# A change to a kernel

A Trainium2 kernel in raw Bass. Each change is traced through the code before it is run; then its result is given, and at the end why.

## The inputs

The reference program's inputs, by name, type and shape:

~~~text
x: float32 [16, 64, 512]
ctx_4096: float32 [16, 64, 512]
pos_BxS2: int32 [16, 64]
mask_BxSxS2_ik0: int32 [16, 64, 64]
L0_attn_mask: int32 [512, 512]
L0_attn_weight: float32 [512, 512]
L0_attn_bias: float32 [512]
L0_xattn_Wq: float32 [512, 4096]
L0_xattn_Wk: float32 [512, 1024]
L0_xattn_Wv: float32 [512, 1024]
L0_xattn_Wo: float32 [4096, 512]
L0_ffn_A: float32 [4, 16, 512]
L0_ffn_B: float32 [4, 512, 16]
L0_ffn_Wr: float32 [4, 512]
~~~

## The kernel

This version passes the check below. Parts that the changes do not touch are left out, as marked.

~~~python
from contextlib import ExitStack
import numpy as np
import concourse.bass as bass
from concourse import mybir
F32 = mybir.dt.float32
F32R = mybir.dt.float32r
I32 = mybir.dt.int32
ALU = mybir.AluOpType
ACT = mybir.ActivationFunctionType
AX = mybir.AxisListType
P = 128
HALF = P // 2
BLK = 32
BANK = 512
# ... lines 15 to 19 left out
EXPERTS, RANK = 4, 16
ER = EXPERTS * RANK
# ... lines 22 to 25 left out
C_IDENT = 0
C_BLOCKS = C_IDENT + P
# ... lines 28 to 44 left out
def decoder_layer(nc, x, ctx_in, pos, smask, w_mask, w_attn, bias, wq, wk, wv, wo, lora_a, lora_b, w_router,
                  consts, out):
    B, S, E = x.shape
    TOK = B * S
    TILES = TOK // P
    CH = E // P
    UTOK = BANK
    UTILES = UTOK // P
    UB = UTOK // S
# ... lines 54 to 56 left out
    UNITS = TOK // UTOK
    ROWS = BANK // BLK
    assert (B, S, E, UNITS, CH, GROUP) == (16, 64, 512, 2, 4, 4)
# ... lines 60 to 66 left out
    with ExitStack() as stack:
        def sb(name, shape, dt=F32):
            return stack.enter_context(nc.sbuf_tensor(name, shape, dt))
        def sem(name):
            return stack.enter_context(nc.semaphore(name))
        bank = [stack.enter_context(nc.psum_tensor(f"bank{i}", [P, BANK], F32)) for i in range(8)]
        QK, SC, TR, WO = bank[0:2], bank[2:4], bank[4:6], bank[6:8]
        RING = [*WO, *QK]
        CTX_T = [*TR, *QK, *WO, *TR]
        W_T = [*TR, *WO]
        SMALL_T = TR
# ... lines 78 to 80 left out
        FFN_GT = RING[0:2]
        FFN_Y = [RING[2], RING[3], SC[0], SC[1], RING[0], TR[0], TR[1], RING[2]]
        with ExitStack() as shared:
            k_rot, late_f32 = (shared.enter_context(nc.sbuf_tensor(n, shape, F32)) for n, shape in (
                ("k_rot", [P, KV_HEADS, TOK]), ("late_f32", [P, 10 * BANK])))
        k_split = sb("k_split", [P, KV_HEADS, TOK], F32R)
        late = sb("late", [P, 10 * BANK], F32R)
        con = sb("con", [P, C_END])
        ident = con[:, C_IDENT:C_BLOCKS]
        xnT_hi = sb("xnT_hi", [P, CH, TOK], F32R)
        xnT_lo = sb("xnT_lo", [P, CH, TOK], F32R)
        xacc = sb("xacc", [P, TILES, E])
# ... lines 93 to 100 left out
        mid_hi = sb("mid_hi", [P, GROUP * UTOK], F32R)
        mid_lo = sb("mid_lo", [P, GROUP * UTOK], F32R)
# ... lines 103 to 106 left out
        raw = sb("raw", [P, TILES, E])
        wq_raw, wo_raw = raw[:, 0:CH, :], raw[:, CH:2 * CH, :]
        norm1, norm2 = raw[:, 0:2, :], raw[:, CH:CH + 2, :]
        bias_bc = raw[:, CH + 2, :]
        b_rows = raw[:, CH + 2, 0:CH * ER].rearrange("p (c r) -> p c r", c=CH)
        ar_rows = raw[0:ER + EXPERTS, CH + 3, :]
        q_mem = sb("q_mem", [P, GROUP * UTOK])
        wk_raw = q_mem[:, 0:CH * PW].rearrange("p (c n) -> p c n", c=CH)
        wv_raw = q_mem[:, CH * PW:2 * CH * PW].rearrange("p (c n) -> p c n", c=CH)
        w_rows = k_rot[:, 4:6, :].rearrange("p a (b n) -> p (a b) n", n=E)
        m_rows = k_rot[:, 6:8, :].rearrange("p a (b n) -> p (a b) n", n=E)
        k_now = k_rot[:, 0, :]
        q_rot = (q_mem[:, :].rearrange("p (b h q) -> p b h q", b=UB, h=GROUP),
                 k_rot[:, 1:3, :].rearrange("p a (b h q) -> p (a b) h q", h=GROUP, q=S))
        ffn = k_rot[:, 1:5, :].rearrange("p a (b n) -> p (a b) n", n=E)
        y_scaled, ffn_xT = ffn[:, 0:UTILES, :], ffn[:, UTILES:2 * UTILES, :]
        gated = k_rot[:, 6, 0:UTILES * ER].rearrange("p (i n) -> p i n", i=UTILES)
        rope_tmp = sb("rope_tmp", [P, 4, UTOK])
# ... lines 125 to 131 stand in the diff
        v_now = sb("v_now", [P, TILES, HEAD_DIM])
        wT_hi, wT_lo = (late[:, n * CH * E:(n + 1) * CH * E].rearrange("p (c n) -> p c n", c=CH) for n in range(2))
# ... lines 134 to 140 stand in the diff
            return tuple(m[:, 2 * k:2 * k + 2, t * UTOK:(t + 1) * UTOK] for m in (xnT_hi, xnT_lo))
        def w_part(a, k):
            return tuple(m[:, 2 * k:2 * k + 2, a * PW:(a + 1) * PW] for m in (wq_hi, wq_lo))
        def raw_part(a, k):
            return wq_raw[:, 2 * k:2 * k + 2, a * PW:(a + 1) * PW]
        def w_extra(n):
            return tuple(pair(k_split[:, n, i * BANK:(i + 1) * BANK]) for i in range(2))
        X_OF = {1: x_part(0, 0), 2: x_part(1, 0), 3: x_part(1, 1),
                4: (pair(k_split[:, 3, :]), pair(k_split[:, 4, :])),
                5: x_part(0, 1),
                6: (pair(late[:, 2 * BANK:4 * BANK]), pair(late[:, 4 * BANK:6 * BANK])),
                7: (pair(late[:, 6 * BANK:8 * BANK]), pair(late[:, 8 * BANK:10 * BANK]))}
        W_OF = {1: w_part(0, 0), 2: w_part(0, 1), 3: w_extra(5), 4: w_part(1, 1), 5: w_part(1, 0), 6: w_extra(6), 7: w_extra(7)}
        A11_RAW, A12_RAW, A21_RAW, A22_RAW = (raw_part(a, k) for a in range(2) for k in range(2))
        RAW_OF = {1: A11_RAW, 2: A12_RAW, 4: A22_RAW, 7: A11_RAW, 5: A21_RAW, 6: A22_RAW, 3: A12_RAW}
# ... lines 156 to 158 left out
        X6_F32, X7_F32 = pair(late_f32[:, 4 * BANK:6 * BANK]), pair(late_f32[:, 8 * BANK:10 * BANK])
        FIRST_FAST = 3
        FIRST_SUM = {n: pair(k_rot[:, n, BANK:2 * BANK]) for n in (5, 6, 7)}
        arT = sb("arT", [P, CH, ER + EXPERTS])
# ... lines 163 to 168 left out
        block_sum = sb("block_sum", [P, CH, E // SPARSE_BLOCK])
        block_on = sb("block_on", [P, CH, E // SPARSE_BLOCK])
# ... lines 171 to 184 left out
        a_stats = sb("a_stats", [ER + EXPERTS, 6])
        a_mean = sb("a_mean", [ER + EXPERTS, 2])
        d_ident, d_con, d_pos, d_mask, d_w, d_bias, d_cap, d_small = (sem(n) for n in (
            "d_ident", "d_con", "d_pos", "d_mask", "d_w", "d_bias", "d_cap", "d_small"))
        d_ctx = [sem(f"d_ctx{i}") for i in range(TILES)]
        d_x = [sem(f"d_x{i}") for i in range(TILES)]
        d_wk, d_wv, d_wq, d_v, d_k = (sem(n) for n in ("d_wk", "d_wv", "d_wq", "d_v", "d_k"))
        d_wo = [sem(f"d_wo{i}") for i in range(2)]
        d_stored = [sem(f"d_stored{i}") for i in range(2)]
        d_out = sem("d_out")
        d_kept = [sem(f"d_kept{i}") for i in range(2)]
        c11_filled, c21_filled, t1_filled = sem("c11_filled"), sem("c21_filled"), sem("t1_filled")
        w_summed, w_rounded, w_ready = sem("w_summed"), sem("w_rounded"), sem("w_ready")
        x_joined, x_summed, x_rounded, x_ready = (sem(n) for n in ("x_joined", "x_summed", "x_rounded", "x_ready"))
        m1_kept, u_kept = sem("m1_kept"), sem("u_kept")
        c11_added, t1_added = sem("c11_added"), sem("t1_added")
        qk_filled, qk_act, qk_dve = sem("qk_filled"), sem("qk_act"), sem("qk_dve")
        block_filled, block_copied = sem("block_filled"), sem("block_copied")
        v_filled, v_copied = sem("v_filled"), sem("v_copied")
        tr_filled, tr_act, tr_dve = sem("tr_filled"), sem("tr_act"), sem("tr_dve")
        wo_filled, x_added = sem("wo_filled"), sem("x_added")
        scores_ready, pT_ready = sem("scores_ready"), sem("pT_ready")
        o_filled, o_hi, o_lo = sem("o_filled"), sem("o_hi"), sem("o_lo")
        wk_hi_done, wk_split, wv_hi_done, wv_split = (sem(n) for n in ("wk_hi_done", "wk_split", "wv_hi_done", "wv_split"))
        wq_hi_done, wq_split, wo_hi_done, wo_split = (sem(n) for n in ("wq_hi_done", "wq_split", "wo_hi_done", "wo_split"))
# ... lines 210 to 216 stand in the diff
        biased = sem("biased")
        rope_sin, rotated = sem("rope_sin"), sem("rotated")
        s_turned, capped, maxed, max_moved, max_full, shift_done = (sem(n) for n in (
# ... lines 220 to 228 stand in the diff
        QK_K = UNITS
        QK_Q = QK_K + KV_HEADS * UNITS
        ADDED_1 = TILES
        LAST = KV_HEADS * UNITS - 1
        def norm1_index(p):
            return 0 if isinstance(p, int) and p == 0 else 2 * p - 1
        def norm2_index(p):
            return 2 * PAIRS - 1 if isinstance(p, int) and p == PAIRS - 1 else 2 * p + 2
        def v_bank(v):
            return SC[v % 2][:, :].rearrange("p (t g d) -> p t g d", t=2, g=2)
        def late_v_stage(v):
            return raw[:, TILES - 4 + v, :]
        def v_stage(v):
            return turned[:, v % 2, :].rearrange("p (g t d) -> p t g d", t=2, g=2)
        def ring(t, n):
# ... lines 244 to 269 left out
        def wait_summed(engine, i, g):
            engine.wait_ge(w_summed, 4 * (g - FIRST_FAST) + SUM_PLACE[i])
        def wait_rounded(engine, i, g):
            engine.wait_ge(w_rounded, weight_count(i, g))
        def wait_ready(engine, i, g):
            engine.wait_ge(w_ready, weight_count(i, g))
        def u_count(i, g, j):
            return 4 * (g - FIRST_FAST) + {6: 0, 7: 2}[i] + j + 1
        def t1_count(i, g, j):
            return 4 * (g - FIRST_FAST) + {5: 0, 3: 2}[i] + j + 1
        def o_bank(t, r, par):
            return TR[par] if r else ring(t, par)
        def o_rows(b):
            return b[:, :].rearrange("p (i h q) -> p i h q", i=2, h=GROUP)
        def o_view(m, r, par):
            v = m.rearrange("p h (r i par q) -> p r par i h q", r=2, i=2, par=2)
# ... lines 286 to 291 stand in the diff
        @block.sync
        def _(sp):
            def load_ctx(n):
                sp.dma_start(raw[:, n, :], ctx_rows[n * P:(n + 1) * P, :]).then_inc(d_ctx[n], 16)
            def load_x(n):
                sp.dma_start(xacc[:, n, :], x_rows[n * P:(n + 1) * P, :]).then_inc(d_x[n], 16)
            def load_pair(dst, src, p, done):
                sp.dma_start(dst, src.rearrange("(c k) n -> k c n", k=P)[:, :, bass.ds(p * PW, PW)]).then_inc(done, 16)
            def load_wq(g):
                sp.dma_start(wq_raw, wq.rearrange("(c k) n -> k c n", k=P)[:, :, bass.ds(g * HW, HW)]).then_inc(d_wq, 16)
            def load_wo(g, part):
                heads = slice(2 * part, 2 * part + 2)
                sp.dma_start(wo_raw[:, heads, :],
                             wo[bass.ds(g * HW, HW), :].rearrange("(h d) n -> d h n", d=P)[:, heads, :]).then_inc(d_wo[part], 16)
            sp.dma_start(ident, consts[:, C_IDENT:C_BLOCKS]).then_inc(d_ident, 16)
            for n in range(TILES):
# ... lines 308 to 332 left out
            sp.dma_start(bias_bc, bias.unsqueeze(0).broadcast_to([P, E])).then_inc(d_bias, 16)
# ... lines 334 to 342 left out
            mask_blocks = smask.rearrange("(n par) (i q) (kh k) -> par kh i q n k", par=2, i=2, kh=2)
# ... lines 344 to 365 left out
            sp.dma_start(ar_rows[0:ER, :], lora_a.rearrange("e r k -> (e r) k")).then_inc(d_small, 16)
            sp.dma_start(ar_rows[ER:ER + EXPERTS, :], w_router).then_inc(d_small, 16)
# ... lines 368 to 423 left out
            for n in range(TILES):
                sp.wait_ge(f_added if n < UTILES else f_out, n % UTILES + 1)
# ... lines 426 to 428 left out
        def _(pe):
# ... lines 430 to 433 left out
            def transpose_tile(dst, rows, n=CH):
                for c in range(n):
                    t = pe.transpose(dst[:, c * P:(c + 1) * P], rows[:, c * P:(c + 1) * P], ident)
                return t
            def project_v(p, v, tiles=(0, 1), first=False):
                if 0 in tiles and (not isinstance(p, int) or 4 * p + v >= 2):
                    pe.wait_ge(v_copied, 4 * p + v - 1)
                for j in tiles:
                    tile = 2 * v + j
                    tok = slice(tile * P, (tile + 1) * P)
# ... lines 444 to 473 left out
            pe.matmul(WO[0][:, 0:CH * (E // SPARSE_BLOCK)], con[:, C_BLOCKS:C_IOTA],
                      block_sum[:, :, :].rearrange("p c b -> p (c b)"), start=True, stop=True).then_inc(block_filled, 1)
            def transpose_w(c):
                pe.wait_ge(w_masked, 1)
                for r in range(CH):
                    m = pe.transpose(W_T[c][:, r * P:(r + 1) * P], w_rows[:, r, c * P:(c + 1) * P], ident)
                m.then_inc(tr_filled, 1)
            def transpose_small():
                pe.wait_ge(a_step, 3)
                pe.wait_ge(d_small, 16 * (2 + CH))
                pe.wait_ge(tr_dve, TR_SETUP + 4 * PAIRS)
                for c in range(CH):
                    m = pe.transpose(SMALL_T[0][:, c * P:c * P + ER + EXPERTS], ar_rows[:, c * P:(c + 1) * P],
                                     con[0:ER + EXPERTS, 0:ER + EXPERTS])
                m.then_inc(small_turned, 1)
                for c in range(CH):
                    m = pe.transpose(SMALL_T[1][0:ER, c * P:(c + 1) * P], b_rows[:, c, :], ident)
                m.then_inc(small_turned, 1)
            def project_k_tile(p, h, t, by_head=False):
                n, b = (2 * t + h, h) if by_head else (2 * h + t, t)
                pe.wait_ge(qk_dve, QK_K + 4 * p + n - 1)
                tok = slice(t * UTOK, (t + 1) * UTOK)
                col = slice(h * HEAD_DIM, (h + 1) * HEAD_DIM)
# ... lines 497 to 511 left out
            def linear(p, j):
                pe.wait_ge(tr_dve, TR_SETUP + 4 * p + j + 1)
                hi, lo = xn1T_hi, xn1T_lo
                for c in range(CH):
                    cols = slice(c * P, (c + 1) * P)
                    m = mm3(WO[j][:, :], (hi[:, cols], lo[:, cols]),
# ... lines 518 to 557 left out
            def late_v(v):
                pe.wait_ge(shift_done, v - 1)
                for j in range(2):
                    tok = slice((2 * v + j) * P, (2 * v + j + 1) * P)
# ... lines 562 to 565 left out
            def project_q(u, t, h, new_wq=None):
                tok = slice(t * UTOK, (t + 1) * UTOK)
                col = slice(h * HEAD_DIM, (h + 1) * HEAD_DIM)
                for c in range(CH):
                    if new_wq is not None and h == 0:
                        pe.wait_ge(wq_split, new_wq + c + 1)
                    m = mm3(q_bank(u, t, h)[:, :], (wq_hi[:, c, col], wq_lo[:, c, col]),
                            (xnT_hi[:, c, tok], xnT_lo[:, c, tok]), c == 0, c == CH - 1)
                m.then_inc(qk_filled, 1)
            def next_q(u, t, h, new_wq=None):
                if h < 2:
                    pe.wait_ge(x_added, ADDED_1 + UTILES * (u - 2) + h + 3)
# ... lines 578 to 587 left out
            def scores(u, t):
# ... lines 589 to 591 left out
                for bp in range(UB // 2):
                    for par in range(2):
                        batch = 2 * bp + par
                        m = pe.matmul(SC[bp // 2][row_half(par), (bp % 2) * 256:(bp % 2 + 1) * 256],
                                      k_now[:, t * UTOK + batch * S:t * UTOK + (batch + 1) * S],
# ... lines 597 to 599 left out
            def times_v(g, u, t, tiles_out=2):
                pe.wait_ge(d_v, 16 * g + 16)
                if tiles_out:
                    pe.wait_ge(x_added, ADDED_1 + UTILES * (u - 1) + tiles_out)
                for r in range(2):
# ... lines 605 to 607 left out
                    for i in range(2):
                        for par in range(2):
                            cols = slice(i * 256, (i + 1) * 256)
                            m = pe.matmul(o_bank(t, r, par)[:, cols], v_now[row_half(par), t * UTILES + 2 * r + i, :],
                                          pT[row_half(par), r, cols], start=True, stop=True)
                    m.then_inc(o_filled, 1)
            def project_out(u, i, dst):
                w_hi, w_lo = (wq_hi, wq_lo) if isinstance(u, int) and u >= LAST - 1 else (wo_hi, wo_lo)
                pe.wait_ge(o_lo, 4 * u + 2 * (i // 2) + 2)
                tok = slice(i * P, (i + 1) * P)
# ... lines 618 to 633 left out
            for h in range(GROUP):
                if h < 2:
                    pe.wait_ge(qk_dve, QK_Q - 1 + h)
                else:
                    pe.wait_ge(x_added, ADDED_1 - 3 + h)
# ... lines 639 to 648 left out
            def multiply(i, j, dst, first=True, last=True):
                (w_hi, w_lo), (x_hi, x_lo) = W_OF[i], X_OF[i]
                col = slice(j * P, (j + 1) * P)
# ... lines 652 to 664 left out
            def odd_unit(g, last=False):
                u = 2 * g + 1
                pe.wait_ge(c11_added, fast_count(g + 1, 1))
                pe.wait_ge(x_added, ADDED_1 + UTILES * (u - 2) + 3)
# ... lines 669 to 705 left out
            def last_even_unit(g):
                u = 2 * g + 2
                pe.wait_ge(x_added, ADDED_1 + UTILES * (u - 2) + 2)
# ... lines 709 to 717 left out
            def even_unit(g):
# ... lines 719 to 722 left out
                for j in range(2):
                    pe.wait_ge(x_added, ADDED_1 + UTILES * (u - 2) + (4 if j else 1))
# ... lines 725 to 757 left out
            for i in range(2, UTILES):
                pe.wait_ge(x_added, ADDED_1 + UTILES * 3 + i - 1)
# ... lines 760 to 767 left out
            def ffn_transpose(*tiles):
                for n in tiles:
                    if n < 2:
                        pe.wait_ge(s_turned, 2 * LAST + 2)
                    pe.wait_ge(x_added, ADDED_1 + UTILES * (LAST - 1) + n + 1)
                    if n >= 2:
                        pe.wait_ge(tr_act, TR_STAGE1 + n - 1)
                    transpose_tile(FFN_X[n % 2], xacc[:, n, :]).then_inc(tr_filled, 1)
            def ffn_down(*tiles):
                for n in tiles:
                    if n == 0:
                        pe.wait_ge(o_lo, 4 * LAST + 4)
                    pe.wait_ge(tr_act, TR_STAGE1 + n + 1)
                    j = n % UTILES
                    for c in range(CH):
                        m = pe.matmul(FFN_MG[n // UTILES][:, j * P:j * P + ER + EXPERTS],
                                      ffn_xT[:, j, c * P:(c + 1) * P], arT[:, c, :], start=(c == 0), stop=(c == CH - 1))
# ... lines 785 to 806 stand in the diff
                project_out(LAST, i, LAST_OUT[i])
            pe.wait_ge(x_added, ADDED_1 + UTILES * (LAST - 3) + 4)
            times_v(KV_HEADS - 1, LAST - 1, 0, tiles_out=0)
            pe.wait_ge(x_added, ADDED_1 + UTILES * (LAST - 2) + 4)
            scores(LAST, 1)
            for i in range(UTILES):
                output_tile(KV_HEADS - 1, LAST - 1, 0, i)
            ffn_transpose(0, 1)
            times_v(KV_HEADS - 1, LAST, 1)
            ffn_transpose(2, 3)
            last_out(0)
            last_out(1)
            last_out(2)
            last_out(3)
            ffn_down(0, 1, 2, 3)
            ffn_transpose(4, 5)
# ... lines 823 to 830 left out
        def _(act):
            def copy(dst, src):
                return act.activation(dst, src, ACT.Copy)
# ... lines 834 to 839 left out
            def swap_halves(use, src):
# ... lines 841 to 843 left out
                copy(swapped[0:HALF, b, :], src[HALF:P, :])
                copy(swapped[HALF:P, b, :], src[0:HALF, :]).then_inc(qk_act, 1)
            def copy_v(p, v):
# ... lines 847 to 849 left out
                copy(v_stage(v), v_bank(v)).then_inc(v_copied, 1)
            def ctx_hi(n):
                act.wait_ge(tr_filled, n + 1)
                copy(tok_tile(ctxT_hi, n), bank_chunks(CTX_T[n])).then_inc(tr_act, 1)
            def cosines(t):
                act.wait_ge(qk_filled, t + 1)
                tok = slice(t * UTOK, (t + 1) * UTOK)
                copy(cosT[0:HALF, tok], QK[t][0:HALF, :])
                copy(cosT[HALF:P, tok], QK[t][0:HALF, :]).then_inc(qk_act, 1)
# ... lines 859 to 861 left out
            for c in range(CH):
                copy(wv_hi[:, c, :], wv_raw[:, c, :]).then_inc(wv0_hi_done, 1)
            copy_v(0, 0)
            act.wait_ge(d_con, 32)
            copy(table_hi, table).then_inc(table_hi_done, 1)
            copy_v(0, 1)
            act.wait_ge(d_wk, 16)
            copy(wk_hi, wk_raw).then_inc(wk_hi_done, 1)
            copy_v(0, 2)
            cosines(0)
            cosines(1)
            act.wait_ge(block_filled, 1)
            copy(block_on[:, :, :].rearrange("p c b -> p (c b)"), WO[0][:, 0:CH * (E // SPARSE_BLOCK)]).then_inc(block_copied, 1)
            copy_v(0, 3)
            def weight_hi(c):
                act.wait_ge(tr_filled, TR_W + c + 1)
                copy(wT_hi[:, c, :], W_T[c][:, :]).then_inc(tr_act, 1)
            def small_weights():
                act.wait_ge(small_turned, 1)
# ... lines 881 to 887 stand in the diff
                    act.wait_ge(wo_filled, 2 * p + 1)
                copy(xn1T_hi, TR[j][:, :]).then_inc(tr_act, 1)
            def round_wk(p):
                act.wait_ge(d_wk, 16 * p + 16)
                act.wait_ge(qk_filled, QK_K + 4 * p)
                copy(wk_hi, wk_raw).then_inc(wk_hi_done, 1)
            def second_norm_hi(p):
                for j in range(2):
                    act.wait_ge(tr_filled, TR_SETUP + 4 * p + 2 + j + 1)
                    copy(tok_tile(xnT_hi, 2 * p + j), bank_chunks(TR[j])).then_inc(tr_act, 1)
            def swap_k(p, h):
                for t in range(UNITS):
                    swap_halves((QK_K + 4 * p, 2 * h + t), QK[t])
            def late_copy_v(v):
                act.wait_ge(v_filled, 4 * (PAIRS - 1) + v + 1)
                copy(late_v_stage(v).rearrange("p (g t d) -> p t g d", t=2, g=2),
                     TR[v % 2][:, :].rearrange("p (t g d) -> p t g d", t=2, g=2)).then_inc(v_copied, 1)
            def round_wv(p):
                act.wait_ge(d_wv, 16 * p + 16)
                copy(wv_hi, wv_raw).then_inc(wv_hi_done, 1)
# ... lines 908 to 939 left out
            def round_wq(g):
                act.wait_ge(d_wq, 16 * g + 16)
                act.wait_ge(qk_filled, QK_Q - 2 if isinstance(g, int) and g == 0 else QK_Q + 2 * GROUP * g)
                for c in range(CH):
                    copy(wq_hi[:, c, :], wq_raw[:, c, :]).then_inc(wq_hi_done, 1)
            def round_wo(g):
                act.wait_ge(wo_filled, TILES * (g + 1))
                for h in range(GROUP):
                    if h % 2 == 0:
                        act.wait_ge(d_wo[h // 2], 16 * g + 16)
                    copy(wo_hi[:, h, :], wo_raw[:, h, :]).then_inc(wo_hi_done, 1)
            def swap_q(u, t, h):
                swap_halves((QK_Q + GROUP * u, h), q_bank(u, t, h))
            def shift_halves(dst, src, j):
                part = slice(0, 2) if j is None else slice(j, j + 1)
                for quad in range(P // BLK):
                    other = quad ^ 1
                    c = copy(dst[quad * BLK:(quad + 1) * BLK, part, :], src[other * BLK:(other + 1) * BLK, part, :])
# ... lines 958 to 968 left out
            def output_hi(u, t, *halves):
                for r in halves or range(2):
                    act.wait_ge(o_filled, 2 * u + r + 1)
                    for par in range(2):
                        copy(o_view(oT_hi, r, par), o_rows(o_bank(t, r, par))).then_inc(o_hi, 1)
# ... lines 974 to 1008 left out
            def round_weight(i, g):
# ... lines 1010 to 1017 left out
                copy(W_OF[i][0], weight_sum(i, g)).then_inc(w_rounded, 1)
            def round_x(i, src, done, n):
                act.wait_ge(done, n)
                copy(X_OF[i][0], src).then_inc(x_rounded, 1)
            def keep(i, g, j, dst, done):
                wait_filled(act, i, g, j)
                copy(dst, by_batch(RING[2 + j][:, :])).then_inc(done, 1)
# ... lines 1025 to 1030 left out
            def swap_sum(u, h, src, done, n):
# ... lines 1032 to 1035 left out
                copy(by_batch(swapped[0:HALF, b, :]), src[HALF:P])
                copy(by_batch(swapped[HALF:P, b, :]), src[0:HALF]).then_inc(qk_act, 1)
# ... lines 1038 to 1045 left out
            def round_wo_head(g, h):
# ... lines 1047 to 1050 left out
                copy(wo_hi[:, h, :], wo_raw[:, h, :]).then_inc(wo_hi_done, 1)
# ... lines 1052 to 1120 left out
                odd_unit(g)
                even_unit(g)
            odd_unit(KV_HEADS - 2, last=True)
            last_even_unit(KV_HEADS - 2)
            for n in range(2):
                act.wait_ge(d_wo[n], 16 * KV_HEADS)
            wait_filled(act, 5, KV_HEADS - 1, 1)
            for h in range(GROUP):
                copy(wq_hi[:, h, :], wo_raw[:, h, :]).then_inc(wo_hi_done, 1)
            output_hi(LAST - 1, 0)
            def ffn_copy_xT(*tiles):
                for n in tiles:
                    act.wait_ge(tr_filled, TR_STAGE1 + n + 1)
                    if n >= UTILES:
                        act.wait_ge(f_mg, n - UTILES + 1)
                    copy(ffn_xT[:, n % UTILES, :], FFN_X[n % 2][:, :]).then_inc(tr_act, 1)
# ... lines 1137 to 1147 stand in the diff
            for j in range(2):
                move_sum(LAST, j)
            ffn_copy_xT(0, 1)
            output_hi(LAST, 1)
            ffn_copy_xT(2, 3, 4, 5)
            ffn_exp(0)
            ffn_copy_xT(6, 7)
            def ffn_scale(n):
# ... lines 1156 to 1167 stand in the diff
            def tt(dst, a, b, op):
                return dve.tensor_tensor(dst, a, b, op)
            def tok_tile(m, n):
                return m[:, :, bass.ds(n * P, P)]
            def bank_chunks(b):
                return b[:, :].rearrange("p (c t) -> p c t", c=CH)
            def by_batch(a):
                return a.rearrange("p (b k) -> p b k", k=S)
            def lo_part(dst_lo, value, hi):
                return tt(dst_lo, value, hi.bitcast(F32), ALU.subtract)
            def carry_wait():
                dve.memset(tick[:, :], 0.0)
            def layernorm_stats(n, m, rows):
                carry_wait()
                for j in range(m):
                    dve.bn_stats(stats[:, j, :], rows(j)).then_inc(ln_stats, 1)
# ... lines 1184 to 1190 left out
            def layernorm_apply(n, m, rows, dst):
                for j in range(m):
                    dve.wait_ge(ln_rstd, n + j + 1)
                    dve.tensor_scalar(dst(j), rows(j), mean_var[:, j, 0:1], rstd[:, j, :],
                                      ALU.subtract, ALU.mult).then_inc(ln_out, 1)
            def layernorm_pair(pair, rows, dst):
                layernorm_stats(2 * pair, 2, rows)
                layernorm_apply(2 * pair, 2, rows, dst)
# ... lines 1199 to 1206 left out
            def ctx_lo(n):
                dve.wait_ge(tr_act, n + 1)
                lo_part(tok_tile(ctxT_lo, n), bank_chunks(CTX_T[n]), tok_tile(ctxT_hi, n)).then_inc(tr_dve, 1)
# ... lines 1210 to 1212 left out
            for c in range(CH):
                dve.wait_ge(wv0_hi_done, c + 1)
                lo_part(wv_lo[:, c, :], wv_raw[:, c, :], wv_hi[:, c, :]).then_inc(wv0_split, 1)
# ... lines 1216 to 1221 left out
            for t in range(UNITS):
                for c in range(MAX_POS // P):
                    limit, op = {0: (0.0, ALU.max), MAX_POS // P - 1: (float(MAX_POS - 1), ALU.min)}.get(c, (None, None))
                    number = con[:, C_IOTA + c:C_IOTA + c + 1]
                    dst, src = onehot[t][:, c, :], pos_f[:, t * UTOK:(t + 1) * UTOK]
# ... lines 1227 to 1231 left out
            lo_part(table_lo, table, table_hi).then_inc(table_split, 1)
# ... lines 1233 to 1235 left out
            def sines(t):
                dve.wait_ge(qk_act, t + 1)
                tok = slice(t * UTOK, (t + 1) * UTOK)
# ... lines 1239 to 1247 left out
            def weight_lo(c):
                dve.wait_ge(tr_act, TR_W + c + 1)
                lo_part(wT_lo[:, c, :], W_T[c][:, :], wT_hi[:, c, :]).then_inc(tr_dve, 1)
            def rope(use, src, dst, t):
                b = use_parity(use)
                n = use[0] + use[1] - QK_K
                tok = slice(t * UTOK, (t + 1) * UTOK)
# ... lines 1255 to 1260 left out
            def rope_k(p, h, t, by_head=False):
                n, b = (2 * t + h, h) if by_head else (2 * h + t, t)
                dst = k_rot[:, bass.ds(2 * p + h, 1), t * UTOK:(t + 1) * UTOK].rearrange("p o k -> p (o k)")
                rope((QK_K + 4 * p, n), QK[b], by_batch(dst), t)
            def first_norm_lo(p, j):
                dve.wait_ge(tr_act, TR_SETUP + 4 * p + j + 1)
                lo_part(xn1T_lo, TR[j][:, :], xn1T_hi).then_inc(tr_dve, 1)
            def second_norm_lo(p):
                for j in range(2):
                    dve.wait_ge(tr_act, TR_SETUP + 4 * p + 2 + j + 1)
                    lo_part(tok_tile(xnT_lo, 2 * p + j), bank_chunks(TR[j]), tok_tile(xnT_hi, 2 * p + j)).then_inc(tr_dve, 1)
            def add_linear(p, j):
                rows = x_rows_of(p)(j)
                dve.wait_ge(biased, 2 * p + j + 1)
                dve.wait_ge(wo_filled, 2 * p + j + 1)
                tt(rows, rows, WO[j][:, :], ALU.add).then_inc(x_added, 1)
            def second_norm_stats(p):
                dve.wait_ge(x_added, 2 * p + 2)
# ... lines 1279 to 1331 left out
            second_norm_apply(PAIRS - 1)
            dve.wait_ge(d_small, 16 * (2 + CH))
            dve.bn_stats(a_stats[:, :], ar_rows).then_inc(a_step, 1)
            dve.wait_ge(a_step, 1)
            dve.bn_aggr(a_mean[:, :], a_stats[:, :]).then_inc(a_step, 1)
            dve.wait_ge(a_step, 2)
            dve.tensor_scalar(ar_rows, ar_rows, a_mean[:, 0:1], None, ALU.subtract).then_inc(a_step, 1)
            def by_block(a):
                return a.rearrange("p (n k) -> p n k", k=BLK)
            def spread(a):
                return a.unsqueeze(2).broadcast_to([P, ROWS, BLK])
            def turn_scores(u, j):
                if not isinstance(u, int) or 0 < u != LAST - 1:
                    dve.wait_ge(o_lo, 4 * u)
                elif u:
                    dve.wait_ge(pT_ready, 2 * u)
# ... lines 1348 to 1354 stand in the diff
                dve.wait_ge(s_turned, 2 * u + j + 1)
                n = t * UTILES + 2 * j
                a = turned_bank(u, j)[:, :].rearrange("p (n h k) -> p n h k", n=2, h=GROUP)
                tt(a, a, cap[:, n:n + 2, :, :].rearrange("p n i k -> p n (i k)").unsqueeze(2)
                   .broadcast_to([P, 2, GROUP, S]), ALU.min).then_inc(capped, 1)
            def find_max(u, j):
                dve.wait_ge(capped, 2 * u + j + 1)
                dve.tensor_reduce(half_max[:, j, :], by_block(turned_bank(u, j)[:, :]), AX.X, ALU.max).then_inc(maxed, 1)
            def join_max(u, j=None):
                part, done, n = (slice(0, 2), 2, 2) if j is None else (slice(j, j + 1), j + 1, 1)
                dve.wait_ge(maxed, 2 * u + done)
                dve.wait_ge(max_moved, 2 * u + done)
                tt(row_max[:, part, :], half_max[:, part, :], other_max[:, part, :], ALU.max).then_inc(max_full, n)
            def shift(u, j):
                dve.wait_ge(max_full, 2 * u + j + 1)
                tt(by_block(turned[:, j, :]), by_block(turned_bank(u, j)[:, :]), spread(row_max[:, j, :]),
# ... lines 1371 to 1374 left out
            def join_sum(u, j=None):
                part, done, n = (slice(0, 2), 2, 2) if j is None else (slice(j, j + 1), j + 1, 1)
# ... lines 1377 to 1388 left out
            def output_lo(u, t, *halves):
                for r in halves or range(2):
                    for par in range(2):
                        dve.wait_ge(o_hi, 4 * u + 2 * r + par + 1)
                        lo_part(o_view(oT_lo, r, par), o_rows(o_bank(t, r, par)), o_view(oT_hi, r, par)).then_inc(o_lo, 1)
            def q_cos(u, t, h):
# ... lines 1395 to 1397 left out
                tt(cos_part[:, b, :], q_bank(u, t, h)[:, :], cosT[:, t * UTOK:(t + 1) * UTOK], ALU.mult).then_inc(qk_dve, 1)
# ... lines 1399 to 1406 left out
            def add_output(u, t, i, src):
                dve.wait_ge(wo_filled, TILES + UTILES * u + i + 1)
                rows = xacc[:, t * UTILES + i, :]
                tt(rows, rows, src[:, :], ALU.add).then_inc(x_added, 1)
# ... lines 1411 to 1443 left out
            def sum_cos(u, h, t, src):
# ... lines 1445 to 1447 left out
                tt(by_batch(cos_part[:, b, :]), src, by_batch(cosT[:, t * UTOK:(t + 1) * UTOK]), ALU.mult).then_inc(qk_dve, 1)
# ... lines 1449 to 1602 left out
                add_output(u - 1, 1 - t, 0, ring(t, 0))
                q_add(u + 1, 3)
                add_output(u - 1, 1 - t, 1, ring(t, 1))
                turn_probs(u, 0)
                turn_probs(u, 1)
                if u == 4:
                    add_c11(FIRST_FAST, 0)
                    add_c11(FIRST_FAST, 1)
                last_two = RING[0:2] if u == 4 else (ring(t, 2), ring(t, 3))
                add_output(u - 1, 1 - t, 2, last_two[0])
                add_output(u - 1, 1 - t, 3, last_two[1])
            for n in range(2):
                dve.wait_ge(d_stored[n], 32 * PAIRS - 16)
            dve.wait_ge(cap_step, 2)
            for h in range(GROUP):
                if h == 2:
# ... lines 1619 to 1627 stand in the diff
            unit(3, 1)
            unit(4, 0)
            with dve.Fori(2, KV_HEADS - 2) as g:
                odd_unit(g)
                even_unit(g)
            last_odd_unit(KV_HEADS - 2)
            last_even_unit(KV_HEADS - 2)
            def ffn_stats(*tiles):
                done = 4 * PAIRS + tiles[-1] + 1
                carry_wait()
                for j, n in enumerate(tiles):
                    dve.bn_stats(stats[:, j, :], xacc[:, n, :]).then_inc(ln_stats, 1)
                dve.wait_ge(ln_stats, done)
                carry_wait()
                for j in range(len(tiles)):
                    dve.bn_aggr(mean_var[:, j, :], stats[:, j, :]).then_inc(ln_aggr, 1)
# ... lines 1644 to 1646 left out
            def ffn_gates(t):
# ... lines 1648 to 1652 left out
                dve.wait_ge(f_mg, UTILES * (t + 1))
                rstds = f_rstd[:, t * UTILES:(t + 1) * UTILES]
                dve.wait_ge(ln_rstd, 4 * PAIRS + UTILES * (t + 1))
                tt(logits, inner[:, :, ER:ER + EXPERTS], rstds.unsqueeze(2).broadcast_to([P, UTILES, EXPERTS]),
                   ALU.mult).then_inc(f_logit, 1)
                dve.wait_ge(f_logit, t + 1)
                dve.tensor_reduce(g_max[:, :], logits, AX.X, ALU.max).then_inc(f_max, 1)
                tt(equal, grid(logits, 2), grid(logits, 3), ALU.is_equal).then_inc(f_cmp, 1)
                dve.wait_ge(f_max, t + 1)
                tt(centred, logits, g_max[:, :].unsqueeze(2).broadcast_to([P, UTILES, EXPERTS]),
                   ALU.subtract).then_inc(f_centred, 1)
                tt(above, grid(logits, 2), grid(logits, 3), ALU.is_gt)
                dve.wait_ge(f_cmp, 3 * t + 1)
                tt(equal, equal, con[:, C_TRIL:C_END].rearrange("p (e f) -> p e f", e=EXPERTS).unsqueeze(1)
                   .broadcast_to([P, UTILES, EXPERTS, EXPERTS]), ALU.mult).then_inc(f_cmp, 1)
                dve.wait_ge(f_cmp, 3 * t + 2)
                tt(above, above, equal, ALU.add).then_inc(f_cmp, 1)
                dve.wait_ge(f_cmp, 3 * t + 3)
                dve.tensor_reduce(rank, above, AX.X, ALU.add).then_inc(f_rank, 1)
                dve.wait_ge(f_exp, t + 1)
                dve.wait_ge(f_rank, t + 1)
                dve.scalar_tensor_tensor(out=chosen, in0=rank, scalar=1.5, in1=centred,
                                         op0=ALU.is_lt, op1=ALU.mult).then_inc(f_chosen, 1)
                dve.wait_ge(f_chosen, t + 1)
                if t:
                    dve.wait_ge(f_gT, t)
                tt(gated.rearrange("p i (e r) -> p i e r", e=EXPERTS),
                   inner[:, :, 0:ER].rearrange("p i (e r) -> p i e r", e=EXPERTS),
                   chosen.unsqueeze(3).broadcast_to([P, UTILES, EXPERTS, RANK]), ALU.mult).then_inc(f_gated, 1)
                dve.tensor_reduce(g_sum[:, :], chosen, AX.X, ALU.add).then_inc(f_sum, 1)
                dve.wait_ge(f_sum, t + 1)
                dve.reciprocal(g_inv[:, :], g_sum[:, :]).then_inc(f_inv, 1)
# ... lines 1685 to 1695 stand in the diff
                dve.scalar_tensor_tensor(out=xacc[:, n, :], in0=FFN_Y[n][:, :], scalar=g_scale[:, n:n + 1],
                                         in1=xacc[:, n, :], op0=ALU.mult, op1=ALU.add).then_inc(f_out, 1)
            def add_last(i):
                add_output(LAST, 1, i, LAST_OUT[i])
            output_lo(LAST - 1, 0)
            for j in range(2):
                turn_scores(LAST, j)
                cap_scores(LAST, 1, j)
                find_max(LAST, j)
            join_max(LAST, 0)
            shift(LAST, 0)
            join_max(LAST, 1)
            shift(LAST, 1)
            add_output(LAST - 1, 0, 0, ring(1, 0))
            find_sum(LAST, 0)
# ... lines 1711 to 1717 left out
            turn_probs(LAST, 1)
            add_output(LAST - 1, 0, 2, ring(1, 2))
            add_output(LAST - 1, 0, 3, ring(1, 3))
            output_lo(LAST, 1)
            dve.wait_ge(x_added, ADDED_1 + UTILES * LAST)
            ffn_stats(0, 1)
            ffn_stats(2, 3)
            add_last(0)
            add_last(1)
            dve.wait_ge(x_added, ADDED_1 + UTILES * LAST + 2)
            ffn_stats(4, 5)
            add_last(2)
            dve.wait_ge(x_added, ADDED_1 + UTILES * LAST + 3)
            ffn_stats(6)
            add_last(3)
# ... lines 1733 to 1741 stand in the diff
        def _(pool):
            def lo_part(dst_lo, value, hi):
                return pool.tensor_tensor(dst_lo, value, hi.bitcast(F32), ALU.subtract)
            def inverse_std_tiles(n, m):
                for j in range(m):
                    pool.wait_ge(ln_var, n + j + 1)
                    pool.tensor_tensor(rstd[:, j, :], var_eps[:, j, :], minus_half[:, :], ALU.pow).then_inc(ln_rstd, 1)
            def inverse_std(pair):
                inverse_std_tiles(2 * pair, 2)
            def split_wk(p):
                pool.wait_ge(wk_hi_done, p + 1)
                lo_part(wk_lo, wk_raw, wk_hi).then_inc(wk_split, 1)
            def add_bias(p):
                for j in range(2):
                    pool.wait_ge(ln_out, 2 * norm1_index(p) + j + 1)
                    rows = xacc[:, bass.ds(2 * p + j, 1), :].rearrange("p o e -> p (o e)")
                    pool.tensor_tensor(rows, rows, bias_bc, ALU.add).then_inc(biased, 1)
            def split_wv(p):
                pool.wait_ge(wv_hi_done, p)
                lo_part(wv_lo, wv_raw, wv_hi).then_inc(wv_split, 1)
# ... lines 1762 to 1766 left out
            pool.tensor_tensor(w_blocks, w_blocks, block_sum[:, :, :].rearrange("p c b -> p (c b)").unsqueeze(2)
                               .broadcast_to([P, CH * (E // SPARSE_BLOCK), SPARSE_BLOCK]), ALU.mult).then_inc(w_masked, 1)
# ... lines 1769 to 1782 left out
            def split_wq(g):
                for c in range(CH):
                    pool.wait_ge(wq_hi_done, CH * g + c + 1)
                    lo_part(wq_lo[:, c, :], wq_raw[:, c, :], wq_hi[:, c, :]).then_inc(wq_split, 1)
            def split_wo(g):
                for h in range(GROUP):
                    pool.wait_ge(wo_hi_done, GROUP * g + h + 1)
                    lo_part(wo_lo[:, h, :], wo_raw[:, h, :], wo_hi[:, h, :]).then_inc(wo_split, 1)
            def q_sin(u, t, h):
                n, b = QK_Q + GROUP * u + h, h % 2
                pool.wait_ge(qk_act, n + 1)
                pool.tensor_tensor(swapped[:, b, :], swapped[:, b, :], sinT[:, t * UTOK:(t + 1) * UTOK],
                                   ALU.mult).then_inc(rope_sin, 1)
            def normalise(u, j):
                pool.wait_ge(inverted, 2 * u + j + 1)
                rows = turned[:, j, :].rearrange("p (n k) -> p n k", k=BLK)
                pool.tensor_tensor(rows, rows, row_inv[:, j, :].unsqueeze(2).broadcast_to([P, ROWS, BLK]),
# ... lines 1800 to 1819 left out
            def split_x(i, value):
                pool.wait_ge(x_rounded, X_PLACE[i])
                lo_part(X_OF[i][1], value, X_OF[i][0]).then_inc(x_ready, 1)
# ... lines 1823 to 1830 left out
            def split_weight(i, g):
                wait_rounded(pool, i, g)
                lo_part(W_OF[i][1], weight_sum(i, g), W_OF[i][0]).then_inc(w_ready, 1)
# ... lines 1834 to 1932 left out
            for h in range(GROUP):
                pool.wait_ge(wo_hi_done, GROUP * (KV_HEADS - 1) + h + 1)
                lo_part(wq_lo[:, h, :], wo_raw[:, h, :], wq_hi[:, h, :]).then_inc(wo_split, 1)
# ... lines 1936 to 1938 left out
            for n in range(UTILES):
                pool.wait_ge(f_scaled, n + 1)
                pool.tensor_tensor(xacc[:, n, :], xacc[:, n, :], y_scaled[:, n, :], ALU.add).then_inc(f_added, 1)
# ... lines 1942 to 1958 left out
~~~

## The check

Each version is built for the chip and then run in the instruction-level simulator with its race detector on. The run must end, and the outputs must be finite and agree with the reference within bounds. A version can fail by a data race, a semaphore race, a deadlock, NaN or inf, wrong values, a read of memory that it has not written, or a refusal by the build. The simulator fills memory that was never written with NaN and refuses most reads of bytes that still belong to an earlier tile.

## Change 1, to the kernel above

~~~diff
--- before.py
+++ after.py
@@ -125,7 +125,7 @@
         swapped, cos_part = rope_tmp[:, 0:2, :], rope_tmp[:, 2:4, :]
         pos_f = rope_tmp[:, 0:2, :].rearrange("p a b -> p (a b)")
         pos_i = rope_tmp[:, 2:4, :].rearrange("p a b -> p (a b)").bitcast(I32)
-        gm_split = xnT_hi[:, 0, 0:UTOK]
+        gated_T = rope_tmp[:, 0, :]
         onehot = [m[:, :, UTOK:TOK] for m in (xnT_hi, xnT_lo)]
         turned = sb("turned", [P, 2, BANK])
         pT = sb("pT", [P, 2, BANK])
@@ -134,7 +134,7 @@
         table = cap[:, :, :, :].rearrange("p b i k -> p (b i k)")
         xn1T_hi, xn1T_lo = late[:, 8 * BANK:9 * BANK], late[:, 9 * BANK:10 * BANK]
         table_hi, table_lo = xn1T_hi, xn1T_lo
-        b_twice, b_low_twice = late[:, 0:E], late[:, E:2 * E]
+        b_twice = late_f32[:, 0:E]
         def pair(m):
             return m.rearrange("p (c n) -> p c n", c=2)
         def x_part(k, t):
@@ -210,7 +210,7 @@
         pos_step, hot_done, const_set, cap_step = sem("pos_step"), sem("hot_done"), sem("const_set"), sem("cap_step")
         table_hi_done, table_split = sem("table_hi_done"), sem("table_split")
         small_turned, small_copied = sem("small_turned"), sem("small_copied")
-        b_hi_done, b_split = sem("b_hi_done"), sem("b_split")
+        b_moved = sem("b_moved")
         wv0_hi_done, wv0_split = sem("wv0_hi_done"), sem("wv0_split")
         blocks_reduced, blocks_flagged, w_masked = sem("blocks_reduced"), sem("blocks_flagged"), sem("w_masked")
         ln_stats, ln_aggr, ln_var, ln_rstd, ln_out = (sem(n) for n in ("ln_stats", "ln_aggr", "ln_var", "ln_rstd", "ln_out"))
@@ -220,9 +220,9 @@
             "s_turned", "capped", "maxed", "max_moved", "max_full", "shift_done"))
         exp_done, summed, sum_moved, sum_full, inverted, probs_ready = (sem(n) for n in (
             "exp_done", "summed", "sum_moved", "sum_full", "inverted", "probs_ready"))
-        f_mg, f_logit, f_max, f_cmp, f_centred, f_exp, f_rank, f_chosen, f_sum, f_inv, f_scale, f_gated, f_gT, f_gT_hi, f_gT_lo, f_y, f_out, f_scaled, f_added, a_step = (
+        f_mg, f_logit, f_max, f_cmp, f_centred, f_exp, f_rank, f_chosen, f_sum, f_inv, f_scale, f_gated, f_gT, f_gT_moved, f_y, f_out, f_scaled, f_added, a_step = (
             sem(n) for n in ("f_mg", "f_logit", "f_max", "f_cmp", "f_centred", "f_exp", "f_rank", "f_chosen",
-                             "f_sum", "f_inv", "f_scale", "f_gated", "f_gT", "f_gT_hi", "f_gT_lo", "f_y", "f_out", "f_scaled", "f_added", "a_step"))
+                             "f_sum", "f_inv", "f_scale", "f_gated", "f_gT", "f_gT_moved", "f_y", "f_out", "f_scaled", "f_added", "a_step"))
         TR_W = TILES
         TR_SETUP = TR_W + CH
         TR_STAGE1 = TR_SETUP + 4 * PAIRS
@@ -286,6 +286,8 @@
             return v[:, r, par]
         def use_parity(use):
             return use[1] % 2
+        def by_tile_pair(a):
+            return a.rearrange("p (i par q) -> p i par q", par=2, q=P)
         def row_half(par):
             return slice(par * HALF, (par + 1) * HALF)
         block = stack.enter_context(nc.Block())
@@ -785,22 +787,21 @@
                     m.then_inc(f_mg, 1)
             def ffn_turn(t):
                 pe.wait_ge(f_gated, t + 1)
-                pe.wait_ge(x_added, ADDED_1 + UTILES * LAST + t + 1)
+                pe.wait_ge(x_added, ADDED_1 + UTILES * LAST + 2)
                 for j in range(UTILES):
-                    m = pe.transpose(FFN_GT[t][0:ER, j * P:(j + 1) * P], gated[:, j, :], ident)
+                    m = pe.transpose(FFN_GT[j % 2][0:ER, j // 2 * P:(j // 2 + 1) * P], gated[:, j, :], ident)
                 m.then_inc(f_gT, 1)
             def ffn_up(*tiles):
                 for n in tiles:
-                    pe.wait_ge(b_split, 2)
-                    pe.wait_ge(f_gT_lo, n // 2 + 1)
+                    pe.wait_ge(b_moved, 1)
+                    pe.wait_ge(f_gT_moved, 2 * (n // UTILES) + 2)
                     if n < 2:
                         pe.wait_ge(x_added, ADDED_1 + UTILES * LAST + n + 3)
                     if n == TILES - 1:
                         pe.wait_ge(f_scaled, 1)
-                    j = n % UTILES
+                    j, rows = n % UTILES, row_half(n % 2)
                     cols = slice(j * P, (j + 1) * P)
-                    pe.matmul(FFN_Y[n][:, :], gm_split[:, cols], b_twice, start=True, stop=False)
-                    pe.matmul(FFN_Y[n][:, :], gm_split[:, cols], b_low_twice, start=False, stop=True).then_inc(f_y, 1)
+                    pe.matmul(FFN_Y[n][:, :], gated_T[rows, cols], b_twice[rows, :], start=True, stop=True).then_inc(f_y, 1)
             def last_out(i):
                 if i < 2:
                     pe.wait_ge(x_added, ADDED_1 + UTILES * (LAST - 1) + i + 3)
@@ -881,7 +882,7 @@
                 copy(arT[:, :, :], bank_chunks(SMALL_T[0])[:, :, 0:ER + EXPERTS]).then_inc(small_copied, 1)
                 act.wait_ge(small_turned, 2)
                 copy(b_twice[0:ER, :], SMALL_T[1][0:ER, :])
-                copy(b_twice[ER:P, :], SMALL_T[1][0:ER, :]).then_inc(b_hi_done, 1)
+                copy(b_twice[ER:P, :], SMALL_T[1][0:ER, :]).then_inc(b_moved, 1)
             def first_norm_hi(p, j):
                 act.wait_ge(tr_filled, TR_SETUP + 4 * p + j + 1)
                 if j:
@@ -1137,11 +1138,11 @@
             def ffn_exp(t):
                 act.wait_ge(f_centred, t + 1)
                 act.activation(g_exp[:, :, :], g_exp[:, :, :], ACT.Exp).then_inc(f_exp, 1)
-            def ffn_gT_hi(t):
+            def ffn_gT_even(t):
                 act.wait_ge(f_gT, t + 1)
                 if t:
                     act.wait_ge(f_y, UTILES)
-                copy(gm_split[0:ER, :], FFN_GT[t][0:ER, :]).then_inc(f_gT_hi, 1)
+                copy(by_tile_pair(gated_T[0:ER, :])[:, :, 0], FFN_GT[0][0:ER, 0:2 * P].rearrange("p (i q) -> p i q", i=2)).then_inc(f_gT_moved, 1)
             for j in range(2):
                 move_max(LAST, j)
             exponentials(LAST)
@@ -1156,12 +1157,12 @@
                 act.wait_ge(f_y, n + 1)
                 act.wait_ge(f_scale, 1)
                 act.activation(y_scaled[:, n, :], FFN_Y[n][:, :], ACT.Copy, scale=g_scale[:, n:n + 1]).then_inc(f_scaled, 1)
-            ffn_gT_hi(0)
+            ffn_gT_even(0)
             ffn_scale(0)
             ffn_exp(1)
             ffn_scale(1)
             ffn_scale(2)
-            ffn_gT_hi(1)
+            ffn_gT_even(1)
             ffn_scale(3)
         @block.vector
         def _(dve):
@@ -1348,7 +1349,7 @@
                 else:
                     dve.wait_ge(tr_dve, TR_SETUP + 4 * PAIRS)
                     dve.wait_ge(small_copied, 1)
-                    dve.wait_ge(b_split, 2)
+                    dve.wait_ge(b_moved, 1)
                 dve.wait_ge(scores_ready, 2 * u + j + 1)
                 dve.transpose(turned_bank(u, j)[:, :], SC[j][:, :]).then_inc(s_turned, 1)
             def cap_scores(u, t, j):
@@ -1619,9 +1620,6 @@
                     second_norm_lo(PAIRS - 1)
                 q_cos(0, 0, h)
                 q_add(0, h)
-            dve.wait_ge(b_hi_done, 1)
-            for rows in (slice(0, ER), slice(ER, P)):
-                lo_part(b_low_twice[rows, :], SMALL_T[1][0:ER, :], b_twice[0:ER, :]).then_inc(b_split, 1)
             first_unit()
             unit(1, 1)
             unit(2, 0)
@@ -1685,11 +1683,12 @@
                 dve.wait_ge(f_inv, t + 1)
                 dve.scalar_tensor_tensor(out=g_scale[:, t * UTILES:(t + 1) * UTILES], in0=g_inv[:, :], scalar=LORA_SCALE, in1=rstds,
                                          op0=ALU.mult, op1=ALU.mult).then_inc(f_scale, 1)
-            def ffn_gT_lo(t):
-                dve.wait_ge(f_gT_hi, t + 1)
-                for i in range(2):
-                    cols = slice(i * 2 * P, (i + 1) * 2 * P)
-                    lo_part(gm_split[ER:P, cols], FFN_GT[t][0:ER, cols], gm_split[0:ER, cols]).then_inc(f_gT_lo, 1)
+            def ffn_gT_odd(t):
+                dve.wait_ge(f_gT, t + 1)
+                if t:
+                    dve.wait_ge(f_y, UTILES)
+                dve.tensor_copy(by_tile_pair(gated_T[ER:P, :])[:, :, 1],
+                                FFN_GT[1][0:ER, 0:2 * P].rearrange("p (i q) -> p i q", i=2)).then_inc(f_gT_moved, 1)
             def ffn_result(n):
                 dve.wait_ge(f_y, n + 1)
                 dve.wait_ge(f_scale, n // UTILES + 1)
@@ -1733,9 +1732,9 @@
             dve.wait_ge(x_added, ADDED_1 + UTILES * LAST + 4)
             ffn_stats(7)
             ffn_gates(0)
-            ffn_gT_lo(0)
+            ffn_gT_odd(0)
             ffn_gates(1)
-            ffn_gT_lo(1)
+            ffn_gT_odd(1)
             for n in range(UTILES, TILES):
                 ffn_result(n)
         @block.gpsimd
~~~

### Trace

1. The hunks, in diff order.
- `gm_split` (in `xnT_hi`) is dropped. `gated_T = rope_tmp[:, 0, :]` is added, fp32, [128, 512].
- `b_twice` becomes `late_f32[:, 0:E]` and `b_low_twice` goes.
- Semaphores: `b_hi_done` and `b_split` become `b_moved`; `f_gT_hi` and `f_gT_lo` become `f_gT_moved`.
- The helper `by_tile_pair` is added.
- PE `ffn_turn`: waits `x_added` +2 and writes `FFN_GT[j % 2]`, columns `j // 2`. PE `ffn_up`: new waits, one fp32 matmul on a row half.
- ACT: the `b_twice` copy increments `b_moved`; `ffn_gT_even` writes partitions 0-63 of `gated_T`.
- DVE: `turn_scores(0)` waits `b_moved`, the low split of B is removed, and `ffn_gT_odd` writes partitions 64-127.

2. `b_twice` storage. `late_f32` closes with `shared`, and `late` follows `k_split` with the same sizes, so `late_f32[:, 0:512]` holds the bytes of the old `late[:, 0:E]`. `X6_F32` already uses the alias this way. `X_OF` starts at `2 * BANK`, and W extras live in `k_split`, so no printed later writer touches columns 0:512. The earlier tenant, `wT_hi`, meets the same ACT copies at the same place as before. Nothing changes there.

3. `b_moved`. Two ACT copies write rows 0:64 and 64:128, and the second increments. Does it cover the first? The Trainium skill's PSUM page says ScalarE's queue is strict FIFO and engine-attached updates fire on completion. Value 1 therefore means both halves are written. `ffn_up` waits for 1.

4. Removed DVE block. It waited `b_hi_done` and read `SMALL_T[1]` = TR[1]. Can TR[1] be overwritten while ACT still copies B? DVE's own transpose into the turned bank for u = 0 waits `small_copied` 1 and `b_moved` 1, and later TR writes are all downstream of it. The removed wait is replaced at the first DVE overwrite. The printed old waits on `b_split` are both converted.

5. Free time of `gated_T`. It is `swapped[:, 0, :]`. The last users are `swap_halves` or `swap_sum` on ACT, `q_sin` on Pool and the rotation add on DVE, all for unit LAST. Is some access still open when ACT writes? The writers wait `f_gT` >= 1, PE increments that after `f_gated` 1, and DVE reaches `ffn_gates(0)` after `turn_scores(LAST, j)`, which waits for scores made from the rotated q. The rotation add needs the Pool product, which needs the ACT swap. Every printed name on `rope_tmp` (`pos_f`, `pos_i`, `cos_part`) is finished by then. The question closes on `act.wait_ge(f_gT, t + 1)` and its DVE twin.

6. Layout. `ffn_turn` for j = 0, 1, 2, 3 writes bank, column: WO0 0:128, WO1 0:128, WO0 128:256, WO1 128:256, rows 0:64. The even copy takes WO0 0:256 as [64, 2, 128] into `[:, :, 0]`: tile columns 0:128 and 256:384. The odd copy takes WO1 into `[:, :, 1]`: 128:256 and 384:512, partitions 64:128. `ffn_up(n)`: n = 0 reads rows 0:64, columns 0:128; n = 3 reads rows 64:128, columns 384:512; n = 6 has j = 2 and reads rows 0:64, columns 256:384. Every byte read was written, and the unwritten quarters are never read. The contraction over 64 rows with the same half of `b_twice` gives gated times B whole. Values come out in plain fp32.

7. Operand legality. Both matmul operands are fp32, starting at partition 0 or 64; `times_v` already uses `row_half` operands with `pT`. The output is 512 fp32 columns, one bank, which the TensorE page allows for all dtypes. DVE's copy has one PSUM input and an SBUF output, with 64 partitions moved from 0 to 64, a shift the old `lo_part` made too. Each copy has matching [64, 2, 128] shapes.

8. Row tiles sharing a bank. The PSUM page warns that two row tiles writing one bank x quadrant collide. Neighbouring tiles alternate rows 0-63 and 64-127. Banks for n = 0..7 are QK0, QK1, SC0, SC1, WO0, TR0, TR1, QK0. The only repeat is n = 7 after n = 0, and `pe.wait_ge(f_scaled, 1)` follows `f_y` 1, so matmul 0 has completed and been read. No collision.

9. First use of both GT banks. `ffn_turn(0)` now writes WO1 as well as WO0. The old waits were +1 for WO0 and +2 for WO1, which match `LAST_OUT` 0 and 1 being read; both calls now wait +2, the count after `add_last(1)`. That add sits in DVE before `ffn_gates(0)`, so no cycle. `FFN_X` and `FFN_MG` are left out; the waits `s_turned` and `o_lo` in front of their writers point to SC and TR, and the old code turned into WO1 as well.

10. Second use: can `ffn_turn(1)` overwrite WO0 or WO1 while the t = 0 copies still read? PE's tail order is left out. `ffn_turn(1)` waits `f_gated` 2. On DVE that increment comes after `ffn_gT_odd(0)`, in order. It also needs `dve.wait_ge(f_exp, 2)`, and ACT runs `ffn_gT_even(0)`, `ffn_scale(0)`, `ffn_exp(1)` in that order. Moreover `ffn_scale(0)` needs `f_y` 1, so `ffn_up(0)`, which waited `f_gT_moved` 2, precedes `ffn_turn(1)` in any order that ends. Both reads are closed. WO0 is later written by `ffn_up(4)` after `f_gT_moved` 4, when both t = 1 copies are finished.

11. Semaphore race on `f_gT_moved`, fed by two engines. The waits are >= 2 for n = 0..3 and >= 4 for n = 4..7. Can ACT's two increments satisfy 2 without DVE? `ffn_gT_even(1)` waits `f_y` 4, so all of tiles 0..3 have passed their wait of 2, which needed one increment from each engine. `ffn_gT_odd(1)` has the same wait. No wait for 1 or 3 exists, so each threshold is met by one set only.

12. Rewrite of `gated_T` at t = 1: `f_y` >= 4 on both engines closes the PE reads of tiles 0..3. ACT and DVE write disjoint partitions and read different banks. For n = 2 and 3 the SC banks need ACT's `ffn_copy_xT(6, 7)` finished, which precedes `ffn_gT_even(0)` on ACT; the count 2 includes it. For n = 5 and 6, TR reads by `ffn_gates(0)` and `ffn_gates(1)` precede `ffn_gT_odd(1)`, included in 4.

13. Progress. f_gated 1, turn 0, both copies, moved 2, tiles 0..3 bring `f_y` to 4; tile 0, scale 0, exp 1, gated 2; then turn 1, the t = 1 copies bring moved to 4, then tiles 4..7. ACT's `ffn_scale(1)` and `(2)` need only `f_y` 2 and 3. No cycle.

14. Weighing. No fault was found. The riskiest new access is `ffn_turn(1)` rewriting WO0 after ACT's even copy; it is closed by `ffn_exp(1)` standing behind that copy and by `pe.wait_ge(f_gT_moved, 2 * (n // UTILES) + 2)` in tile 0. What remains is the unprinted PE tail and the left-out aliases. The forecast is a pass.

Verdict before the run: it passes the check (chance of passing: 88 in 100).

### Result

The version passed the check. It also gave the right result on a Trainium2 chip.

## Why change 1 passed

A near version failed with a data race:

~~~text
PsumBankConflict: PSUM bank conflict (core 0): Activation READ(bank6) and the earlier DVE READ(bank6) both use PSUM bank 6, partitions 0-31, and nothing orders them: the earlier instruction is DVE instruction #773 and engine Activation is only synchronized with DVE instructions through #769.
Prior Instruction I-4944 : DVE TensorCopy wait:S[f_gT]>=1 out=[dt.float32@rope_tmp_set+131200:[[2048, 64], [256, 2], [1, 128]]] in=[dt.float32@bank6_set+128:[[512, 64], [256, 2], [1, 128]]]  update:S[f_gT_moved]++1
[cut]
~~~

From that version to this one:

~~~diff
--- before.py
+++ after.py
@@ -788,7 +788,7 @@
             def ffn_turn(t):
                 pe.wait_ge(f_gated, t + 1)
-                pe.wait_ge(x_added, ADDED_1 + UTILES * LAST + t + 1)
+                pe.wait_ge(x_added, ADDED_1 + UTILES * LAST + 2)
                 for j in range(UTILES):
-                    m = pe.transpose(FFN_GT[t][0:ER, j * P:(j + 1) * P], gated[:, j, :], ident)
+                    m = pe.transpose(FFN_GT[j % 2][0:ER, j // 2 * P:(j // 2 + 1) * P], gated[:, j, :], ident)
                 m.then_inc(f_gT, 1)
             def ffn_up(*tiles):
@@ -1143,5 +1143,5 @@
                 if t:
                     act.wait_ge(f_y, UTILES)
-                copy(by_tile_pair(gated_T[0:ER, :])[:, :, 0], by_tile_pair(FFN_GT[t][0:ER, :])[:, :, 0]).then_inc(f_gT_moved, 1)
+                copy(by_tile_pair(gated_T[0:ER, :])[:, :, 0], FFN_GT[0][0:ER, 0:2 * P].rearrange("p (i q) -> p i q", i=2)).then_inc(f_gT_moved, 1)
             for j in range(2):
                 move_max(LAST, j)
@@ -1689,5 +1689,5 @@
                     dve.wait_ge(f_y, UTILES)
                 dve.tensor_copy(by_tile_pair(gated_T[ER:P, :])[:, :, 1],
-                                by_tile_pair(FFN_GT[t][0:ER, :])[:, :, 1]).then_inc(f_gT_moved, 1)
+                                FFN_GT[1][0:ER, 0:2 * P].rearrange("p (i q) -> p i q", i=2)).then_inc(f_gT_moved, 1)
             def ffn_result(n):
                 dve.wait_ge(f_y, n + 1)
~~~

The delicate place is the pair of copies that fill `gated_T`. ACT's `ffn_gT_even(t)` and DVE's `ffn_gT_odd(t)` both start on `act.wait_ge(f_gT, t + 1)` and its DVE twin, and nothing orders one against the other. Disjoint halves of `gated_T` settle only the SBUF side. `RING = [*WO, *QK]` makes `FFN_GT` bank6 and bank7.

The near version transposed into `FFN_GT[t]`, and both engines read that one bank. Its message shows exactly this: the DVE copy waits `S[f_gT]>=1` and reads `bank6_set+128`, the odd tiles of t = 0. The unordered ACT read of bank6 is not identified further, but is likely `ffn_gT_even(0)`. Separate columns do not help.

The rule is the PSUM page's, and the message agrees: two engines may not access one bank and 32-partition quadrant together, reads against reads included.

Here `FFN_GT[j % 2][0:ER, j // 2 * P:(j // 2 + 1) * P]` puts even tiles in bank6 and odd tiles in bank7; ACT reads only `FFN_GT[0]`, DVE only `FFN_GT[1]`. Since the first turn now also writes bank7, `ADDED_1 + UTILES * LAST + 2` makes it wait for two final adds.

The trace in hindsight. The forecast was right. Step 12 holds the deciding fact, "read different banks", with step 6 deriving which tiles each bank holds. It is stated for the t = 1 rewrite and never posed as a read-against-read conflict for t = 0; step 14 ranked the overwrite of WO0 as riskiest instead. Recounted: thresholds 2 and 4 on `f_gT_moved`, and `FFN_Y` reusing only QK0, at n = 7, both hold. Steps 4, 9 and 12 rested partly on left-out lines: `turned_bank`, `LAST_OUT`, `FFN_X`, `FFN_MG`; step 14 admits the unprinted PE tail. The run settles those for the simulator, and the chip run gave the right result.

To carry over. When one PSUM result is drained by ScalarE and VectorE at once, check that each reads its own bank or quadrant, or that a semaphore orders them. Disjoint columns and read-only access are not enough.
